# A change to a kernel

A Trainium2 kernel in raw Bass. Each change is traced through the code before it is run; then its result is given, and at the end why.

## The inputs

From the reference program:

~~~python
kernel_name = 'mk_flamingo_gated_d2_seqx_r8_b63ef2'
~~~

The reference program's inputs, by name, type and shape:

~~~text
x: float32 [8, 256, 256]
ctx_2048: float32 [8, 64, 256]
g_xattn: float32 [2]
g_ffn: float32 [2]
L0_xattn_Wq: float32 [256, 256]
L0_xattn_Wg: float32 [256, 256]
L0_xattn_bg: float32 [256]
L0_xattn_Wkv: float32 [512, 256]
L0_xattn_Wo: float32 [256, 256]
L0_ffn_router_w: float32 [8, 256]
L0_ffn_w_gate: float32 [8, 256, 176]
L0_ffn_w_up: float32 [8, 256, 176]
L0_ffn_w_down: float32 [8, 176, 256]
L0_ffn_sw_gate: float32 [256, 704]
L0_ffn_sw_up: float32 [256, 704]
L0_ffn_sw_down: float32 [704, 256]
L0_ffn_shared_gate_w: float32 [256]
L1_xattn_Wq: float32 [256, 256]
L1_xattn_bq: float32 [256]
L1_xattn_Wkv: float32 [256, 512]
L1_xattn_bkv: float32 [512]
L1_xattn_Wp: float32 [256, 256]
L1_xattn_bp: float32 [256]
L1_ffn_router_w: float32 [16, 256]
L1_ffn_gate_w: float32 [16, 176, 256]
L1_ffn_up_w: float32 [16, 176, 256]
L1_ffn_down_w: float32 [16, 256, 176]
L1_ffn_shared_gate_w: float32 [704, 256]
L1_ffn_shared_up_w: float32 [704, 256]
L1_ffn_shared_down_w: float32 [256, 704]
L1_ffn_se_gate_w: float32 [1, 256]
~~~

## The kernel

This version passes the check below. Parts that the changes do not touch are left out, as marked.

~~~python
from contextlib import ExitStack
import concourse.bass as bass
from concourse import mybir
F32 = mybir.dt.float32
F16 = mybir.dt.float16
I32 = mybir.dt.int32
U32 = mybir.dt.uint32
ACT = mybir.ActivationFunctionType
ALU = mybir.AluOpType
AX = mybir.AxisListType.X
P = 128
D = 256
C = D // P
HEADS, HD = 16, 16
MAGIC = 1.5 * 2.0 ** 23
SW = 256.0
LN255 = 5.541263545158426
LN_EPS = 1e-5
Z_EPS = 1e-6
HL = ((0, 0), (0, 1), (1, 0))
class Count:
    def __init__(self, sem, start):
        self.sem, self.start = sem, start
def gated_flamingo(nc, a, out, stage=99):
    T = a["x"].shape[0]
    NT = T // P
    CTX = a["ctxT"].shape[1]
    NB = 8
    TB = T // NB
    SB_ = CTX // NB
    KT = CTX // P
    EI = a["dn0"].shape[1]
    EG = 2 * EI
    EC = EI // 2
    SI = a["sdn0"].shape[0]
    SG = 2 * SI
    SCH = SG // P
    SFULL = SI // P
    SREM = SI - SFULL * P
    E = (a["gu0"].shape[0], a["gu1"].shape[0])
    TOPK = (2, 4)
    NS = tuple((T * TOPK[l] + E[l] * (P - 1)) // P for l in range(2))
    xs = [nc.dram_tensor(f"expert_in_{l}", [NS[l] * P, D], F32, kind="Internal").ap() for l in range(2)]
    ys = [nc.dram_tensor(f"expert_out_{l}", [NS[l] * P, D], F32, kind="Internal").ap() for l in range(2)]
    with ExitStack() as ctx:
        def sb(name, shape, dt=F32):
            return ctx.enter_context(nc.sbuf_tensor("sb_" + name, shape, dt))
        def sem(name):
            return ctx.enter_context(nc.semaphore(name))
        PS = ctx.enter_context(nc.psum_tensor("PS", [P, 8, 512], F32))
        x_sb = sb("x_sb", [P, NT, D])
        idf = sb("idf", [P, P])
# ... lines 53 to 65 left out
        EXP_COLS = 16 * (2 * C * EG + 2 * 2 * D)
# ... lines 67 to 69 left out
        GU = (region[:, half:half + 8 * 4 * EG // 1].rearrange("p (e h c n) -> p e h c n", e=8, h=2, c=C),
              region[:, 0:16 * 4 * EG].rearrange("p (e h c n) -> p e h c n", e=16, h=2, c=C))
        DN = (region[0:EC, half + 8 * 4 * EG:EXP_COLS].rearrange("p (e h c n) -> p e h c n", e=8, h=2, c=2),
# ... lines 73 to 77 left out
        KV = xnT[:, :, :, :].rearrange("p h c t -> p h (c t)").rearrange(
# ... lines 79 to 91 left out
        tgw = sb("tgw", [P, 4])
# ... lines 93 to 130 left out
        def steps(eng, total, unroll, lead, tail, fn):
            rounds = (total - lead - tail) // unroll
            for s in range(lead):
                fn(0, s)
            with eng.Fori(0, rounds) as i:
                for s in range(unroll):
                    fn(i * unroll, lead + s)
            for s in range(lead + rounds * unroll, total):
                fn(0, s)
        def at_least(eng, s, base, n):
            if isinstance(base, int) and base + n <= 0:
                return
            assert isinstance(base, int) or n > 0, "a wait on a register's value has to be positive"
            if isinstance(s, Count):
                s, n = s.sem, n + s.start
            if isinstance(base, int):
                if base + n > 0:
                    eng.wait_ge(s, base + n)
            else:
                eng.wait_ge(s, base + n)
        def meet(eng, n):
            eng.drain().then_inc(phase, 1)
            eng.wait_ge(phase, 3 * n)
        w0f, w1f, ctxf = reg32[:, 0:2560], reg32[:, 2560:4608], reg32[:, 4608:5632]
        rwf = [reg32[:, 5632:5632 + C * 9], reg32[:, 5664:5664 + C * 17]]
        def inside(base, s, lo, hi):
            return not isinstance(base, int) or lo <= base + s < hi
        def bc(ap, n):
            return ap.unsqueeze(len(ap.shape)).broadcast_to(list(ap.shape) + [n])
# ... lines 160 to 169 left out
        def stats(t):
            xt = x_sb[:, t, :] if isinstance(t, int) else x_sb[:, t, :].rearrange("p o d -> p (o d)")
            m = mv[:, t, :] if isinstance(t, int) else mv[:, t, :].rearrange("p o d -> p (o d)")
            nc.vector.bn_stats(bst[:, :], xt)
            nc.vector.drain()
            nc.vector.bn_aggr(mv1[:, :], bst[:, :])
            nc.vector.drain()
            nc.vector.tensor_copy(m, mv1[:, :])
        def stats_end(n):
            nc.vector.drain()
            nc.vector.tensor_scalar(ve[:, :], mv[:, :, 1], LN_EPS, None, ALU.add).then_inc(stats_ready, 1)
        def mm3(out_, lhs, rhs, more=False, begun=False):
            for c in range(C):
                for n, (i, j) in enumerate(HL):
                    last = nc.tensor.matmul(out_, lhs(i, c), rhs(j, c), start=(c == 0 and n == 0 and not begun),
                                            stop=(c == C - 1 and n == 2 and not more))
            return last
        KSH = SFULL + 1
        BLK = T // 512
        def both(name, *first):
            s = sem(name)
            return Count(s, 0), Count(s, first[0])
# ... lines 192 to 225 left out
        def route_pe(pe, l):
            n = E[l] + 1
            for t in range(NT + 1):
# ... lines 229 to 235 left out
                if t >= 1:
# ... lines 237 to 240 left out
                    mm3(PS[:, 2 + (t - 1) % 2, 0:n], lambda i, c: xnT[:, i, c, (t - 1) * P:t * P],
                        lambda j, c: rw[l][:, j, c, :]).then_inc(r_lg[l].sem, 1)
            at_least(pe, r_sel[l], 0, 1)
            cnt = PS[:, 0, 0:(NT + 1) * E[l]]
# ... lines 245 to 251 left out
        def route_act(act, l):
            for t in range(NT):
                at_least(act, r_xT[l], 0, t + 1)
                nc.scalar.activation(xnT[:, 0, :, t * P:(t + 1) * P],
                                     PS[:, t % 2, 0:D].rearrange("p (c n) -> p c n", c=C), ACT.Copy).then_inc(r_xh[l].sem, 1)
            at_least(act, r_shift[l], 0, 1)
            nc.scalar.activation(ex[:, :, 0:E[l]], ex[:, :, 0:E[l]], ACT.Exp)
            nc.scalar.activation(sm[:, 1, :], lg[:, :, E[l]], ACT.Exp, scale=-1.0).then_inc(r_exp[l].sem, 1)
            meet(act, 3 + 5 * l)
        def route_dve(dve, l):
            n, k_ = E[l], TOPK[l]
            dve.wait_ge(rstd_ready, 2 + 2 * l)
            for t in range(NT + 2):
                if t < NT:
                    nc.vector.tensor_scalar(xnf[:, t, :], x_sb[:, t, :], mv[:, t, 0:1], rstd[:, t:t + 1],
                                            ALU.subtract, ALU.mult).then_inc(r_xn[l].sem, 1)
                if 1 <= t <= NT:
                    at_least(dve, r_xh[l], 0, t)
                    s = slice((t - 1) * P, t * P)
                    nc.vector.tensor_tensor(xnT[:, 1, :, s], PS[:, (t - 1) % 2, 0:D].rearrange("p (c n) -> p c n", c=C),
                                            xnT[:, 0, :, s], ALU.subtract).then_inc(r_xl[l].sem, 1)
                if t >= 2:
                    at_least(dve, r_lg[l], 0, t - 1)
# ... lines 275 to 277 left out
            L = lg[:, :, 0:n]
            nc.vector.tensor_reduce(sm[:, 0, :], L, AX, ALU.max)
            dve.drain()
            nc.vector.tensor_tensor(ex[:, :, 0:n], L, bc(sm[:, 0, :], n), ALU.subtract).then_inc(r_shift[l].sem, 1)
            for t in range(0, NT, 4):
                gt = wk1[:, 0:2].rearrange("p a b -> p (a b)")[:, 0:4 * n * n].rearrange("p (t e f) -> p t e f", t=4, e=n)
# ... lines 284 to 296 left out
            R = rank[:, :, 0:n]
            nc.vector.tensor_scalar(selm[:, 0:NT, 0:n], R, float(k_), None, ALU.is_lt).then_inc(r_sel[l].sem, 1)
            at_least(dve, r_exp[l], 0, 1)
            hot = wk1[:, 0:2].rearrange("p a b -> p (a b)")[:, 0:NT * n].rearrange("p (t e) -> p t e", e=n)
# ... lines 301 to 349 left out
        def tile_rows(ap, base, s):
            v = ap.rearrange("(t p) d -> t p d", p=P)
            return v[base + s] if isinstance(base, int) else \
                v[bass.ds(base + s, 1), :, :].rearrange("o p d -> (o p) d")
        def ffn_dma(sp, l):
            at_least(sp, scattered[l], 0, 16 * NT * TOPK[l])
            def slot_tile(base, s):
                u = s % 2
                if inside(base, s, 0, NS[l]):
                    at_least(sp, e_xT[l], base, s - 1)
                    sp.dma_start(xg[:, u, :], tile_rows(xs[l], base, s)).then_inc(e_ld[l][u].sem, 16)
                if inside(base, s, 2, NS[l] + 2):
                    at_least(sp, e_y[l], base, s - 1)
                    sp.dma_start(tile_rows(ys[l], base, s - 2), xg[:, 2 + u, :]).then_inc(e_st[l][u].sem, 16)
            steps(sp, NS[l] + 2, 2, 2, 2, slot_tile)
        def ffn_pool(pl, l):
            at_least(pl, r_slots[l], 0, 1)
            pl.wait_ge(zeroed[l], 16)
            for t in range(NT):
                for k in range(TOPK[l]):
                    nc.gpsimd.indirect_dma_start(xs[l][:, :], bass.IndirectOffsetOnAxis(ap=slotu[:, k, t:t + 1], axis=0),
                                                 xnf[:, t, :], None).then_inc(scattered[l].sem, 16)
            for u in range(2):
                at_least(pl, e_st[l][u], 0, 16 * ((NS[l] + 1 - u) // 2))
# ... lines 374 to 380 left out
        def ffn_pe(pe, l):
# ... lines 382 to 411 left out
            def transposes(base, s):
                at_least(pe, e_ld[l][s % 2], base * 8, 16 * (s // 2 + 1))
                at_least(pe, e_xl[l], base, s - 1)
                for c in range(C):
                    last = nc.tensor.transpose(PS[:, s % 2, c * P:(c + 1) * P], xg[:, s % 2, c * P:(c + 1) * P], idf[:, :])
                last.then_inc(e_xT[l].sem, 1)
            def expert(base, s):
                j = slice(base + s, base + s + 1) if isinstance(base, int) else bass.ds(base + s, 1)
                return pe.value_load(texp[0:1, j], min_val=0, max_val=E[l] - 1)
            def slot_tile(base, s):
                u = s % 2
                if inside(base, s, 0, NS[l]):
# ... lines 424 to 427 left out
                    mm3(PS[:, 2 + u, 0:EG], lambda i, c: wkh[:, u, i * D + c * P:i * D + (c + 1) * P],
                        lambda h, c: GU[l][:, bass.ds(e, 1), h, c, :].rearrange("p o n -> p (o n)")).then_inc(e_gu[l].sem, 1)
                    if inside(base, s, 0, NS[l] - 1):
                        transposes(base, s + 1)
                if inside(base, s, 1, NS[l] + 1):
# ... lines 433 to 437 left out
                    mm3(PS[:, 6 + v, 0:D], lambda i, c: wkh[0:EC, 2 + v, i * D + c * P:i * D + (c + 1) * P],
                        lambda h, c: DN[l][:, bass.ds(e, 1), h, c, :].rearrange("p o n -> p (o n)")).then_inc(e_d[l].sem, 1)
                if inside(base, s, 0, NS[l]):
                    at_least(pe, e_h[l], base, s + 1)
# ... lines 442 to 450 left out
        def blocks(eng, fn):
            fn(0, 0)
            fn(0, 1)
            with eng.Fori(0, BLK - 1) as i:
                for s in range(2, KSH + 2):
                    fn(i, s)
            for s in range(2, KSH + 1):
                fn(BLK - 1, s)
        def ffn_act(act, l):
            def shared_step(base, s):
                u, k, b = s % 2, s % KSH, s // KSH
                q6 = base * KSH
                if inside(base, b, 0, BLK):
                    r = P if k < SFULL else SREM
                    at_least(act, s_gu[l], q6, s + 1)
                    at_least(act, s_h[l], q6, s - 1)
                    nc.scalar.activation(wk1[0:r, u, :], PS[0:r, 2 * u, :], ACT.Silu, scale=1 / SW).then_inc(s_silu[l].sem, 1)
                    at_least(act, s_h[l], q6, s + 1)
                    at_least(act, s_d[l], q6, s - 1)
                    nc.scalar.activation(wkh[0:r, u, :], wk1[0:r, 2 + u, :], ACT.Copy).then_inc(s_hh[l].sem, 1)
            blocks(act, shared_step)
            meet(act, 4 + 5 * l)
            def high_x(base, s):
                at_least(act, e_xT[l], base, s + 1)
                at_least(act, e_gu[l], base, s - 1)
                nc.scalar.activation(wkh[:, s % 2, 0:D], PS[:, s % 2, 0:D], ACT.Copy).then_inc(e_xh[l].sem, 1)
            def slot_tile(base, s):
                u = s % 2
                at_least(act, e_gu[l], base, s + 1)
                at_least(act, e_h[l], base, s - 1)
                nc.scalar.activation(wk1[:, u, 0:EI], PS[:, 2 + u, 0:EI], ACT.Silu, scale=1 / SW).then_inc(e_silu[l].sem, 1)
                if inside(base, s, 0, NS[l] - 1):
                    high_x(base, s + 1)
                at_least(act, e_hT[l], base, s + 1)
                at_least(act, e_d[l], base, s - 1)
                nc.scalar.activation(wkh[0:EC, 2 + u, 0:D], PS[0:EC, 4 + u, 0:D], ACT.Copy).then_inc(e_hh[l].sem, 1)
            high_x(0, 0)
            steps(act, NS[l], 2, 2, 1, slot_tile)
            meet(act, 5 + 5 * l)
        def ffn_dve(dve, l):
            def shared_out(base, b):
                at_least(dve, s_d[l], base * KSH, (b + 1) * KSH)
                for i in range(4):
                    if isinstance(base, int):
                        t = 4 * (base + b) + i
                        xt, g = x_sb[:, t, :], sgate[:, t:t + 1]
                    else:
                        t = bass.ds(base * 4 + (4 * b + i), 1)
                        xt, g = x_sb[:, t, :].rearrange("p o d -> p (o d)"), sgate[:, t]
                    last = nc.vector.scalar_tensor_tensor(xt, PS[:, 4 + i, 0:D], g, xt, ALU.mult, ALU.add)
                last.then_inc(s_accr[l].sem, 1)
            def shared_step(base, s):
# ... lines 503 to 506 left out
                if inside(base, b, 0, BLK):
# ... lines 508 to 515 left out
                    nc.vector.tensor_tensor(wkh[0:r, 2 + u, :], wk1[0:r, 2 + u, :], wkh[0:r, u, :],
                                            ALU.subtract).then_inc(s_hl[l].sem, 1)
            blocks(dve, shared_step)
            shared_out(BLK - 1, 0)
            meet(dve, 4 + 5 * l)
            def low_x(base, s):
                at_least(dve, e_xh[l], base, s + 1)
                at_least(dve, e_gu[l], base, s - 1)
                nc.vector.tensor_tensor(wkh[:, s % 2, D:2 * D], PS[:, s % 2, 0:D], wkh[:, s % 2, 0:D],
                                        ALU.subtract).then_inc(e_xl[l].sem, 1)
            def slot_tile(base, s):
                u = s % 2
# ... lines 528 to 539 left out
                if inside(base, s, 0, NS[l]):
                    at_least(dve, e_hh[l], base, s + 1)
                    at_least(dve, e_d[l], base, s - 1)
                    nc.vector.tensor_tensor(wkh[0:EC, 2 + u, D:2 * D], PS[0:EC, 4 + u, 0:D], wkh[0:EC, 2 + u, 0:D],
                                            ALU.subtract).then_inc(e_hl[l].sem, 1)
            low_x(0, 0)
            steps(dve, NS[l] + 1, 2, 3, 2, slot_tile)
# ... lines 547 to 565 left out
        PAIRS = HEADS // 2
        NQ = NT * PAIRS
        q_row = xn32[:, 0:D]
# ... lines 569 to 571 left out
        q_hl = xn32[:, 4 * D:5 * D].bitcast(F16).rearrange("p (h n) -> p h n", h=2)
        o_hl = xn32[:, 5 * D:6 * D].bitcast(F16).rearrange("p (h n) -> p h n", h=2)
# ... lines 574 to 577 left out
        q_ns = [small[:, 4 + u] for u in range(2)]
        o_sum = [small[:, 6 + u] for u in range(2)]
        h_mx = [small[:, 8 + u, 0:2] for u in range(2)]
        h_nb = [small[:, 10 + u, 0:2] for u in range(2)]
        h_e = [wk1[:, 2 * u:2 * u + 2] for u in range(2)]
        h_p = [wkh[:, 2 * u:2 * u + 2] for u in range(2)]
        h_T = [wkh[:, 4 + 2 * u:6 + 2 * u] for u in range(2)]
        def attn1_keys_pe(pe):
            for m in range(C):
                last = mm3(PS[:, 6 + m, :], lambda i, c: wa1[:, i, c, 2 * D + m * P:2 * D + (m + 1) * P],
                           lambda j, c: ctxT[:, j, c, :])
            last.then_inc(p_v, 1)
            for t in range(KT):
                mm3(PS[:, t, 0:D], lambda i, c: ctxT[:, i, c, t * P:(t + 1) * P],
                    lambda j, c: wa1[:, j, c, D:2 * D]).then_inc(p_k, 1)
            pe.wait_ge(p_vq, 1)
            for m in range(C):
                for t in range(KT):
                    last = nc.tensor.transpose(PS[:, 6 + m, :].bitcast(F16)[:, t * P:(t + 1) * P],
                                               wkh[:, m, t * P:(t + 1) * P], idh[:, :])
            last.then_inc(p_vT, 1)
            for t in range(KT):
# ... lines 600 to 602 left out
                for g in range(4):
                    last = nc.tensor.transpose(PS[:, 4 + t % 2, :].bitcast(F16)[:, g * P:(g + 1) * P],
                                               wkh[:, 4 + t, g * P:(g + 1) * P], idh[:, :])
                last.then_inc(p_kT, 1)
        def attn1_keys_act(act):
            act.wait_ge(p_vT, 1)
            for m in range(C):
                last = nc.scalar.activation(Vi[:, :, m * P:(m + 1) * P],
                                            PS[:, 6 + m, :].bitcast(F16)[:, 0:CTX].rearrange("p (t n) -> p t n", n=P),
                                            ACT.Copy)
            last.then_inc(p_vd, 1)
            act.wait_ge(p_zero, 1)
            for t in range(KT):
                act.wait_ge(p_kT, t + 1)
                for f in range(4):
                    r = slice(32 * f, 32 * (f + 1))
                    last = nc.scalar.activation(Kg[r, :, f, t * P:(t + 1) * P],
                                                PS[r, 4 + t % 2, :].bitcast(F16)[:, 0:4 * P].rearrange("p (g n) -> p g n", n=P),
                                                ACT.Copy)
                last.then_inc(p_kd, 1)
        def quantise(dve, x_, y_, s_, r_, n, scale=1.0):
# ... lines 624 to 630 left out
            if scale != 1.0:
                nc.vector.tensor_scalar(r_, r_, scale, None, ALU.mult)
                dve.drain()
            nc.vector.tensor_tensor(y_.rearrange("p (h d) -> p h d", d=HD), xg_, bc(r_, HD), ALU.mult)
            dve.drain()
        def attn1_keys_dve(dve):
# ... lines 637 to 647 left out
            for m in range(C):
                nc.vector.tensor_scalar(wk1[:, m, :], wk1[:, m, :], sm[:, 7, m:m + 1], MAGIC, ALU.mult, ALU.add)
                dve.drain()
                last = nc.vector.tensor_scalar(wkh[:, m, :], wk1[:, m, :], -MAGIC, None, ALU.add)
            last.then_inc(p_vq, 1)
            for t in range(KT):
                dve.wait_ge(p_k, t + 1)
                kf, ki = wk1[:, 2 + t % 2, 0:D], wk1[:, 2 + t % 2, D:2 * D]
                dve.drain()
                nc.vector.scalar_tensor_tensor(kf, PS[:, t, 0:D], 1 / SW, bk[:, :], ALU.mult, ALU.add)
                dve.drain()
                quantise(dve, kf, ki, sm[:, 8, :], sm[:, 9, :], HEADS)
                nc.vector.tensor_scalar(ki, ki, MAGIC, -MAGIC, ALU.add, ALU.add)
                dve.drain()
                k3 = ki.rearrange("p (h d) -> p h d", d=HD)
                nc.vector.tensor_tensor(k3, k3, bc(sm[:, 8, :], HD), ALU.mult)
                dve.drain()
                kk = wkh[:, 4 + t, :].rearrange("p (h i d) -> p h i d", i=2, d=HD)
                nc.vector.tensor_copy(kk[:, :, 0, :], k3)
                dve.drain()
                nc.vector.tensor_tensor(kk[:, :, 1, :], k3, kk[:, :, 0, :], ALU.subtract).then_inc(p_kq, 1)
        def row_of(base, s, ap):
            if isinstance(base, int):
                return ap[:, base + s]
            v = ap[:, bass.ds(base + s, 1)]
            return v if len(ap.shape) == 2 else v.rearrange("p o d -> p (o d)")
        def attn1_pe(pe):
            attn1_keys_pe(pe)
            meet(pe, 6)
            def queries(tb, ts):
                at_least(pe, q_xn, tb, ts + 1)
                at_least(pe, q_xl, tb, ts)
                for c in range(C):
                    last = nc.tensor.transpose(PS[:, 6, c * P:(c + 1) * P], q_row[:, c * P:(c + 1) * P], idf[:, :])
                last.then_inc(q_xT, 1)
                at_least(pe, q_xl, tb, ts + 1)
                at_least(pe, q_xh, tb, ts + 1)
                mm3(PS[:, 7, 0:D], lambda i, c: q_hl[:, i, c * P:(c + 1) * P],
                    lambda j, c: wa1[:, j, c, 0:D]).then_inc(q_ps, 1)
            def query_transposes(tb, ts):
                at_least(pe, q_int, tb, ts + 1)
                for g in range(4):
                    last = nc.tensor.transpose(PS[:, 7, :].bitcast(F16)[:, g * P:(g + 1) * P],
                                               q_i[:, g * P:(g + 1) * P], idh[:, :])
                last.then_inc(q_T, 1)
            def logits(base, s):
                tb, ts, pair, u = base, s // PAIRS, s % PAIRS, s % 2
                b8 = base * PAIRS
                if pair == 0:
                    at_least(pe, q_ready, tb, ts + 1)
                at_least(pe, h_exp, b8, s - 1)
                at_least(pe, h_max, b8, s - 1)
                for h in range(2):
                    head = 2 * pair + h
                    last = nc.tensor.matmul(PS[:, 2 * u + h, :], q_iT[ts % 2][:, head // 4, :], Kpad[:, head, :],
                                            start=True, stop=True)
                last.then_inc(h_qk, 1)
            def values(base, s):
                b8, u = base * PAIRS, s % 2
                at_least(pe, h_int, b8, s + 1)
                at_least(pe, h_pc, b8, s - 1)
                bank = PS[:, 4 + u, :].bitcast(F16)
                for h in range(2):
                    for k in range(KT):
                        last = nc.tensor.transpose(bank[:, (h * KT + k) * P:(h * KT + k + 1) * P],
                                                   h_p[u][:, h, k * P:(k + 1) * P], idh[:, :])
                last.then_inc(h_pT, 1)
            def weighted(base, s):
                b8, u, pair = base * PAIRS, s % 2, s % PAIRS
                at_least(pe, h_pc, b8, s + 1)
                if pair == 0:
                    at_least(pe, o_norm, base, s // PAIRS)
                pt = h_T[u].rearrange("p a b -> p (a b)")
                for h in range(2):
                    head = 2 * pair + h
                    for k in range(KT):
                        last = nc.tensor.matmul(PS[:, 6, D + head * HD:D + (head + 1) * HD],
                                                pt[:, (h * KT + k) * P:(h * KT + k + 1) * P],
                                                Vi[:, k, head * HD:(head + 1) * HD], start=(k == 0), stop=(k == KT - 1))
                last.then_inc(h_pv, 1)
            def output_transposes(tb, ts):
                at_least(pe, o_norm, tb, ts + 1)
                for c in range(C):
                    last = nc.tensor.transpose(PS[:, 7, c * P:(c + 1) * P], o_n[:, c * P:(c + 1) * P], idf[:, :])
                last.then_inc(o_T, 1)
            def project(tb, ts):
                at_least(pe, o_hi, tb, ts + 1)
                at_least(pe, o_lo, tb, ts + 1)
                at_least(pe, o_x, tb, ts)
                mm3(PS[:, 7, D:2 * D], lambda i, c: o_hl[:, i, c * P:(c + 1) * P],
                    lambda j, c: wa1[:, j, c, 3 * D:4 * D]).then_inc(o_y, 1)
            def step(base, s):
                ts, pair = s // PAIRS, s % PAIRS
                if inside(base * PAIRS, s, 0, NQ):
                    logits(base, s)
                if inside(base * PAIRS, s, 1, NQ + 1):
                    values(base, s - 1)
                if inside(base * PAIRS, s, 2, NQ + 2):
                    weighted(base, s - 2)
                if inside(base, ts, 1, NT + 1):
                    if pair == 2:
                        output_transposes(base, ts - 1)
                    if pair == 3:
                        project(base, ts - 1)
                if inside(base, ts, 0, NT - 1):
                    if pair == 4:
                        queries(base, ts + 1)
                    if pair == 6:
                        query_transposes(base, ts + 1)
            queries(0, 0)
            query_transposes(0, 0)
            tiles(pe, step)
            meet(pe, 7)
        def tiles(eng, step):
            for s in range(2 * PAIRS):
                step(0, s)
            n = (NT - 3) // 2
            with eng.Fori(0, n) as i:
                for s in range(2 * PAIRS, 4 * PAIRS):
                    step(i * 2, s)
            for s in range(2 * PAIRS, (NT - 2 * n) * PAIRS + 4):
                step(2 * n, s)
        def attn1_act(act):
            attn1_keys_act(act)
            meet(act, 6)
            def queries(tb, ts):
                at_least(act, q_xT, tb, ts + 1)
                at_least(act, q_ps, tb, ts)
                nc.scalar.activation(q_hl[:, 0, :], PS[:, 6, 0:D], ACT.Copy).then_inc(q_xh, 1)
            def query_copies(tb, ts):
                at_least(act, q_T, tb, ts + 1)
                nc.scalar.activation(q_iT[ts % 2].rearrange("p g n -> p (g n)"), PS[:, 7, :].bitcast(F16)[:, 0:2 * D],
                                     ACT.Copy).then_inc(q_ready, 1)
            def exponentials(base, s):
                b8, u, pair = base * PAIRS, s % 2, s % PAIRS
                v = (s // PAIRS) % 2
                at_least(act, h_max, b8, s + 1)
                at_least(act, h_int, b8, s - 1)
                for h in range(2):
                    head = 2 * pair + h
                    last = nc.scalar.activation(h_e[u][:, h, :], PS[:, 2 * u + h, :], ACT.Exp, bias=h_nb[u][:, h:h + 1],
                                                scale=q_s[v][:, head:head + 1], accum_out=o_sum[v][:, head:head + 1])
                last.then_inc(h_exp, 1)
            def copies(base, s):
                b8, u = base * PAIRS, s % 2
                at_least(act, h_pT, b8, s + 1)
                at_least(act, h_pv, b8, s - 1)
                nc.scalar.activation(h_T[u].rearrange("p a b -> p (a b)"), PS[:, 4 + u, :].bitcast(F16),
                                     ACT.Copy).then_inc(h_pc, 1)
            def output_high(tb, ts):
                at_least(act, o_T, tb, ts + 1)
                at_least(act, o_y, tb, ts)
                for c in range(C):
                    last = nc.scalar.activation(o_hl[:, 0, c * P:(c + 1) * P], PS[:, 7, c * P:(c + 1) * P], ACT.Copy,
                                                scale=sv[:, c:c + 1])
                last.then_inc(o_hi, 1)
            def step(base, s):
                ts, pair = s // PAIRS, s % PAIRS
                if inside(base * PAIRS, s, 0, NQ):
                    exponentials(base, s)
                if inside(base * PAIRS, s, 1, NQ + 1):
                    copies(base, s - 1)
                if inside(base, ts, 1, NT + 1) and pair == 2:
                    output_high(base, ts - 1)
                if inside(base, ts, 0, NT - 1):
                    if pair == 4:
                        queries(base, ts + 1)
                    if pair == 6:
                        query_copies(base, ts + 1)
            queries(0, 0)
            query_copies(0, 0)
            tiles(act, step)
            meet(act, 7)
        def attn1_dve(dve):
            attn1_keys_dve(dve)
            meet(dve, 6)
            dve.wait_ge(rstd_ready, 3)
            def queries(tb, ts):
                at_least(dve, q_xT, tb, ts)
                nc.vector.tensor_scalar(q_row, row_of(tb, ts, x_sb), row_of(tb, ts, mv)[:, 0:1],
                                        row_of(tb, ts, rstd)[:, 0:1] if not isinstance(tb, int) else rstd[:, tb + ts:tb + ts + 1],
                                        ALU.subtract, ALU.mult).then_inc(q_xn, 1)
            def queries_low(tb, ts):
                at_least(dve, q_xh, tb, ts + 1)
                at_least(dve, q_ps, tb, ts)
                nc.vector.tensor_tensor(q_hl[:, 1, :], PS[:, 6, 0:D], q_hl[:, 0, :], ALU.subtract).then_inc(q_xl, 1)
            def query_integers(tb, ts):
                v = ts % 2
                at_least(dve, q_ps, tb, ts + 1)
                nc.vector.scalar_tensor_tensor(q_f, PS[:, 7, 0:D], 1 / SW, bq[:, :], ALU.mult, ALU.add)
                dve.drain()
                at_least(dve, h_exp, tb * PAIRS, (ts - 1) * PAIRS)
                quantise(dve, q_f, q_t, q_s[v], small[:, 0], HEADS, 0.25)
                nc.vector.tensor_scalar(q_ns[v], q_s[v], -1.0, None, ALU.mult)
                at_least(dve, q_T, tb, ts)
                nc.vector.tensor_scalar(q_i.rearrange("p (h i d) -> p h i d", i=2, d=HD),
                                        q_t.rearrange("p (h d) -> p h d", d=HD).unsqueeze(2).broadcast_to([P, HEADS, 2, HD]),
                                        MAGIC, -MAGIC, ALU.add, ALU.add).then_inc(q_int, 1)
            def maxima(base, s):
                b8, u, pair = base * PAIRS, s % 2, s % PAIRS
                v = (s // PAIRS) % 2
                at_least(dve, h_qk, b8, s + 1)
                at_least(dve, h_exp, b8, s - 1)
                nc.vector.tensor_reduce(h_mx[u], PS[:, 2 * u:2 * u + 2, :], AX, ALU.max)
                dve.drain()
                nc.vector.tensor_tensor(h_nb[u], h_mx[u], q_ns[v][:, 2 * pair:2 * pair + 2], ALU.mult)
                dve.drain()
                nc.vector.tensor_scalar(h_nb[u], h_nb[u], LN255, None, ALU.add).then_inc(h_max, 1)
            def integers(base, s):
                b8, u = base * PAIRS, s % 2
                at_least(dve, h_exp, b8, s + 1)
                at_least(dve, h_pT, b8, s - 1)
                nc.vector.tensor_scalar(h_p[u], h_e[u], MAGIC, -MAGIC, ALU.add, ALU.add).then_inc(h_int, 1)
            def normalised(tb, ts):
                v = ts % 2
                at_least(dve, h_pv, tb * PAIRS, (ts + 1) * PAIRS)
                at_least(dve, o_T, tb, ts)
                nc.vector.reciprocal(small[:, 1], o_sum[v])
                dve.drain()
                nc.vector.tensor_tensor(o_n.rearrange("p (h d) -> p h d", d=HD),
                                        PS[:, 6, D:2 * D].rearrange("p (h d) -> p h d", d=HD), bc(small[:, 1], HD),
                                        ALU.mult).then_inc(o_norm, 1)
            def output_low(tb, ts):
                at_least(dve, o_hi, tb, ts + 1)
                at_least(dve, o_y, tb, ts)
                for c in range(C):
                    last = nc.vector.scalar_tensor_tensor(o_hl[:, 1, c * P:(c + 1) * P], PS[:, 7, c * P:(c + 1) * P],
                                                          sv[:, c:c + 1], o_hl[:, 0, c * P:(c + 1) * P],
                                                          ALU.mult, ALU.subtract)
                last.then_inc(o_lo, 1)
            def update(tb, ts):
                at_least(dve, o_y, tb, ts + 1)
                xt = row_of(tb, ts, x_sb)
                nc.vector.scalar_tensor_tensor(xt, PS[:, 7, D:2 * D], tgw[:, 1:2], xt, ALU.mult, ALU.add)
                dve.drain()
                nc.vector.tensor_tensor(xt, xt, bp[:, :], ALU.add).then_inc(o_x, 1)
                dve.drain()
                nc.vector.bn_stats(bst[:, :], xt)
                dve.drain()
                nc.vector.bn_aggr(mv1[:, :], bst[:, :])
                dve.drain()
                nc.vector.tensor_copy(row_of(tb, ts, mv), mv1[:, :])
            def step(base, s):
                ts, pair = s // PAIRS, s % PAIRS
                if inside(base * PAIRS, s, 0, NQ):
                    maxima(base, s)
                if inside(base * PAIRS, s, 1, NQ + 1):
                    integers(base, s - 1)
                if inside(base, ts, 1, NT + 1):
                    if pair == 2:
                        normalised(base, ts - 1)
                    if pair == 3:
                        output_low(base, ts - 1)
                        update(base, ts - 1)
                if inside(base, ts, 0, NT - 1):
                    if pair == 3:
                        queries(base, ts + 1)
                    if pair == 4:
                        queries_low(base, ts + 1)
                    if pair == 5:
                        query_integers(base, ts + 1)
            queries(0, 0)
            queries_low(0, 0)
            query_integers(0, 0)
            tiles(dve, step)
            stats_end(3)
            meet(dve, 7)
        @block.sync
        def _(sp):
            sp.dma_start(ctxf.rearrange("p (c n) -> p c n", c=C),
                         a["ctxT"].rearrange("(c p) n -> p c n", c=C)).then_inc(ld_ctx, 16)
            sp.dma_start(w0f.rearrange("p (c n) -> p c n", c=C),
                         a["wa0"].rearrange("(c p) n -> p c n", c=C)).then_inc(ld_w0, 16)
            sp.dma_start(x_sb[:, :, :], a["x"].rearrange("(t p) d -> p t d", p=P)).then_inc(ld_x, 16)
            sp.dma_start(g4[:, 0:2], a["g_xattn"].rearrange("(o n) -> o n", o=1).broadcast_to([P, 2])).then_inc(ld_small, 16)
            sp.dma_start(g4[:, 2:4], a["g_ffn"].rearrange("(o n) -> o n", o=1).broadcast_to([P, 2])).then_inc(ld_small, 16)
            for dst, name in ((bq, "bq"), (bk, "bk"), (bp, "bp")):
                sp.dma_start(dst[:, :], a[name].rearrange("(o n) -> o n", o=1).broadcast_to([P, D])).then_inc(ld_small, 16)
            sp.dma_start(bv[:, :], a["bvT"]).then_inc(ld_small, 16)
            sp.dma_start(bg[:, :], a["bgT"]).then_inc(ld_small, 16)
            sp.dma_start(w1f.rearrange("p (c n) -> p c n", c=C),
                         a["wa1"].rearrange("(c p) n -> p c n", c=C)).then_inc(ld_w1, 16)
            for l in range(2):
                sp.dma_start(rwf[l].rearrange("p (c n) -> p c n", c=C),
                             a[f"rw{l}"].rearrange("(c p) n -> p c n", c=C)).then_inc(ld_rw, 16)
            if stage >= 3:
                sp.wait_ge(const_ready, 1)
# ... lines 935 to 937 left out
            def load(slot, rounds, src, cols, rows=P):
                at_least(sp, stg_split[slot], *rounds)
                sp.dma_start(stg[0:rows, slot, 0:cols].rearrange("p (c n) -> p c n", n=src.shape[-1]), src)\
                    .then_inc(stg_loaded[slot], 16)
            def load_layer(l, r0):
# ... lines 943 to 950 left out
                def two_experts(base, s):
                    for k in range(2):
                        e = base * 2 + 2 * s + k if isinstance(base, int) else bass.ds(base * 2 + (2 * s + k), 1)
                        ge = a[f"gu{l}"][e] if isinstance(base, int) else a[f"gu{l}"][e, :, :].rearrange("o h n -> (o h) n")
                        de = a[f"dn{l}"][e] if isinstance(base, int) else a[f"dn{l}"][e, :, :].rearrange("o h n -> (o h) n")
                        load(2 * k, (base, r0 + 2 + s), ge.rearrange("(c p) n -> p c n", c=C), 2 * EG)
                        load(2 * k + 1, (base, r0 + 2 + s), de.rearrange("(c p) n -> p c n", c=2), 2 * D, EC)
# ... lines 958 to 961 left out
            if stage >= 6:
# ... lines 963 to 967 left out
                sp.wait_ge(out_done, 16 * NT)
            else:
                sp.wait_ge(phase, 3 * {0: 1, 1: 2, 2: 3, 3: 5, 4: 7, 5: 8}[stage])
                sp.dma_start(out.rearrange("(t p) d -> p t d", p=P), x_sb[:, :, :]).then_inc(out_done, 16)
                sp.wait_ge(out_done, 16)
        def split_on_pool(pl, slot, seen, cols, hi, lo, rows=P):
            pl.wait_ge(stg_loaded[slot], seen)
            w = stg[0:rows, slot, 0:cols]
            s = swb[0:rows, 0:1].broadcast_to([rows, cols])
            nc.gpsimd.tensor_tensor(hi, w, s, ALU.mult)
            nc.gpsimd.tensor_tensor(w, w, s, ALU.mult)
            pl.drain()
            return nc.gpsimd.tensor_tensor(lo, w, hi, ALU.subtract).then_inc(stg_split[slot], 1)
        def split_layer(pl, l, r0):
            if l == 1:
# ... lines 983 to 1042 left out
        def _(act):
            act.wait_ge(ld_ctx, 16)
            nc.scalar.activation(ctxT[:, 0].rearrange("p c n -> p (c n)"), ctxf, ACT.Copy).then_inc(hi_done, 1)
            act.wait_ge(ld_w0, 16)
            nc.scalar.activation(wa0[:, 0].rearrange("p c n -> p (c n)"), w0f, ACT.Copy, scale=SW).then_inc(hi_done, 1)
            act.wait_ge(ld_w1, 16)
            nc.scalar.activation(wa1[:, 0].rearrange("p c n -> p (c n)"), w1f, ACT.Copy, scale=SW).then_inc(hi_done, 1)
            act.wait_ge(ld_rw, 32)
            for l in range(2):
                nc.scalar.activation(rw[l][:, 0].rearrange("p c n -> p (c n)"), rwf[l], ACT.Copy, scale=SW).then_inc(hi_done, 1)
            act.wait_ge(ld_small, 112)
            nc.scalar.activation(tg[:, :], g4[:, :], ACT.Tanh).then_inc(tg_ready, 1)
            for t in range(KT):
# ... lines 1056 to 1060 left out
                nc.scalar.activation(wk1[:, 2 * u, D:2 * D], PS[:, u, 0:D], ACT.Relu, scale=1 / SW)
                nc.scalar.activation(wkh[:, 2 * u, 0:D], PS[:, u, D:2 * D], ACT.Copy, scale=1 / SW).then_inc(kv_parts, 1)
                act.wait_ge(kv_k, t + 1)
                nc.scalar.activation(wkh[:, 2 * u + 1, 0:D], wk1[:, 2 * u + 1, 0:D], ACT.Copy).then_inc(kv_kh, 1)
                for b in (2 * t, 2 * t + 1):
                    act.wait_ge(sum_f, b + 1)
                    nc.scalar.activation(KV[:, 0, b].rearrange("p m k e -> p (m k e)"), la_t[b % 2],
                                         ACT.Copy).then_inc(sum_hi, 1)
            meet(act, 1)
            if stage >= 1:
                def batch(base, s):
                    u = s % 2
                    if inside(base, s, 0, NB):
                        at_least(act, a_xT, base, s + 1)
                        nc.scalar.activation(la_xh, PS[:, 0, :], ACT.Copy).then_inc(a_xh, 1)
                        at_least(act, a_qg, base, s + 1)
                        at_least(act, a_phi, base, s)
# ... lines 1078 to 1085 left out
                        at_least(act, a_nd, base, s)
                        nc.scalar.activation(la_ph, la_phi, ACT.Copy).then_inc(a_phih, 1)
                    if inside(base, s, 1, NB + 1):
                        at_least(act, a_nd, base, s)
# ... lines 1090 to 1092 left out
                        at_least(act, a_out, base, s - 1)
                        nc.scalar.activation(la_oh, la_og, ACT.Copy).then_inc(a_ogh, 1)
                steps(act, NB + 1, 2, 2, 1, batch)
                meet(act, 2)
# ... lines 1097 to 1107 left out
        def _(dve):
            nc.vector.memset(z_eps[:, :], Z_EPS)
            dve.wait_ge(hi_done, 1)
            nc.vector.tensor_tensor(ctxT[:, 1].rearrange("p c n -> p (c n)"), ctxf,
                                    ctxT[:, 0].rearrange("p c n -> p (c n)"), ALU.subtract).then_inc(lo_done, 1)
            for n, (w, f) in enumerate(((wa0, w0f), (wa1, w1f), (rw[0], rwf[0]), (rw[1], rwf[1]))):
                dve.wait_ge(hi_done, n + 2)
# ... lines 1115 to 1121 left out
            dve.drain()
            nc.vector.tensor_scalar(tg[:, 0:1], tgw[:, 0:1], 0.5, None, ALU.mult).then_inc(tgw_ready, 1)
            dve.wait_ge(const_ready, 2)
            for t in range(KT):
                u = t % 2
                dve.wait_ge(kv_parts, t + 1)
                nc.vector.scalar_tensor_tensor(wk1[:, 2 * u + 1, 0:D], wk1[:, 2 * u, 0:D], 1.0, wk1[:, 2 * u, D:2 * D],
                                               ALU.min, ALU.add).then_inc(kv_k, 1)
                nc.vector.scalar_tensor_tensor(wkh[:, 2 * u, D:2 * D], PS[:, u, D:2 * D], 1 / SW, wkh[:, 2 * u, 0:D],
                                               ALU.mult, ALU.subtract)
                dve.wait_ge(kv_kh, t + 1)
                nc.vector.tensor_tensor(wkh[:, 2 * u + 1, D:2 * D], wk1[:, 2 * u + 1, 0:D], wkh[:, 2 * u + 1, 0:D],
                                        ALU.subtract).then_inc(kv_kl, 1)
                dve.wait_ge(sum_ps, t + 1)
                for b in (2 * t, 2 * t + 1):
# ... lines 1137 to 1148 left out
            if stage >= 1:
                dve.wait_ge(rstd_ready, 1)
                def normalise(base, s):
                    at_least(dve, a_xT, base, s - 1)
                    for i in range(2):
                        row = 2 * (s % 2) + i
                        if isinstance(base, int):
                            t = 2 * (base + s) + i
                            xt, m, r = x_sb[:, t, :], mv[:, t, 0:1], rstd[:, t:t + 1]
                        else:
                            t = bass.ds(base * 2 + (2 * s + i), 1)
                            xt, m, r = x_sb[:, t, :].rearrange("p o d -> p (o d)"), mv[:, t, 0], rstd[:, t]
                        last = nc.vector.tensor_scalar(xnf[:, row, :], xt, m, r, ALU.subtract, ALU.mult)
                    last.then_inc(a_xn, 1)
                def batch(base, s):
                    if inside(base, s, 0, NB):
                        at_least(dve, a_xh, base, s + 1)
                        at_least(dve, a_qg, base, s)
                        nc.vector.tensor_tensor(la_xl, PS[:, 0, :], la_xh, ALU.subtract).then_inc(a_xl, 1)
                        if inside(base, s, 0, NB - 1):
                            normalise(base, s + 1)
                        at_least(dve, a_act, base, s + 1)
                        at_least(dve, a_phih, base, s)
                        nc.vector.scalar_tensor_tensor(la_phi, la_e, 1.0, la_r, ALU.min, ALU.add).then_inc(a_phi, 1)
                        at_least(dve, a_phih, base, s + 1)
                        at_least(dve, a_nd, base, s)
                        nc.vector.tensor_tensor(la_pl, la_phi, la_ph, ALU.subtract).then_inc(a_phil, 1)
                    if inside(base, s, 1, NB + 1):
                        at_least(dve, a_den, base, s)
# ... lines 1178 to 1185 left out
                        at_least(dve, a_out, base, s - 1)
                        nc.vector.tensor_tensor(la_ol, la_og, la_oh, ALU.subtract).then_inc(a_ogl, 1)
                        at_least(dve, a_out, base, s)
                        b = base + (s - 1) if isinstance(base, int) else None
# ... lines 1190 to 1219 left out
            def keys_values(t):
                last = mm3(PS[:, t % 2, :], lambda i, c: ctxT[:, i, c, t * P:(t + 1) * P],
                           lambda j, c: wa0[:, j, c, 2 * D:4 * D])
                last.then_inc(kv_ps, 1)
# ... lines 1224 to 1247 left out
                    def front_t():
                        at_least(pe, a_xn, base, s + 1)
                        at_least(pe, a_xl, base, s)
                        for i in range(2):
                            for c in range(C):
                                last = nc.tensor.transpose(PS[:, 0, c * TB + i * P:c * TB + (i + 1) * P],
                                                           xnf[:, 2 * (s % 2) + i, c * P:(c + 1) * P], idf[:, :])
                        last.then_inc(a_xT, 1)
# ... lines 1256 to 1302 left out
_INS = ["x", "ctxT", "wa0", "wa1", "rw0", "rw1", "gu0", "gu1", "dn0", "dn1", "sgu0", "sgu1", "sdn0", "sdn1",
# ... lines 1304 to 1329 left out
def kernel(**inputs):
# ... lines 1331 to 1335 left out
    aps = {k: nc.dram_tensor(k, v.shape, _mybir.dt.from_np(v.dtype), kind="ExternalInput").ap()
           for k, v in arrays.items()}
    shape = inputs["x"].shape
    out = nc.dram_tensor("out", (shape[0] * shape[1], shape[2]), _mybir.dt.float32, kind="ExternalOutput").ap()
# ... lines 1340 to 1343 left out
~~~

## The check

Each version is built for the chip and then run in the instruction-level simulator with its race detector on. The run must end, and the outputs must be finite and agree with the reference within bounds. A version can fail by a data race, a semaphore race, a deadlock, NaN or inf, wrong values, a read of memory that it has not written, or a refusal by the build. The simulator fills memory that was never written with NaN and refuses most reads of bytes that still belong to an earlier tile.

## Change 1, to the kernel above

~~~diff
--- before.py
+++ after.py
@@ -676,12 +676,12 @@
             meet(pe, 6)
             def queries(tb, ts):
                 at_least(pe, q_xn, tb, ts + 1)
-                at_least(pe, q_xl, tb, ts)
+                at_least(pe, o_x, tb, ts - 2)
                 for c in range(C):
-                    last = nc.tensor.transpose(PS[:, 6, c * P:(c + 1) * P], q_row[:, c * P:(c + 1) * P], idf[:, :])
+                    last = nc.tensor.transpose(PS[:, 7, c * P:(c + 1) * P], q_row[:, c * P:(c + 1) * P], idf[:, :])
                 last.then_inc(q_xT, 1)
+            def query_products(tb, ts):
                 at_least(pe, q_xl, tb, ts + 1)
-                at_least(pe, q_xh, tb, ts + 1)
                 mm3(PS[:, 7, 0:D], lambda i, c: q_hl[:, i, c * P:(c + 1) * P],
                     lambda j, c: wa1[:, j, c, 0:D]).then_inc(q_ps, 1)
             def query_transposes(tb, ts):
@@ -727,35 +727,39 @@
                 last.then_inc(h_pv, 1)
             def output_transposes(tb, ts):
                 at_least(pe, o_norm, tb, ts + 1)
+                at_least(pe, q_ready, tb, min(ts + 3, NT - tb) if isinstance(tb, int) else ts + 3)
                 for c in range(C):
                     last = nc.tensor.transpose(PS[:, 7, c * P:(c + 1) * P], o_n[:, c * P:(c + 1) * P], idf[:, :])
                 last.then_inc(o_T, 1)
             def project(tb, ts):
                 at_least(pe, o_hi, tb, ts + 1)
                 at_least(pe, o_lo, tb, ts + 1)
-                at_least(pe, o_x, tb, ts)
-                mm3(PS[:, 7, D:2 * D], lambda i, c: o_hl[:, i, c * P:(c + 1) * P],
+                mm3(PS[:, 7, 0:D], lambda i, c: o_hl[:, i, c * P:(c + 1) * P],
                     lambda j, c: wa1[:, j, c, 3 * D:4 * D]).then_inc(o_y, 1)
             def step(base, s):
                 ts, pair = s // PAIRS, s % PAIRS
-                if inside(base * PAIRS, s, 0, NQ):
-                    logits(base, s)
+                if inside(base * PAIRS, s, 0, NQ - 1):
+                    logits(base, s + 1)
                 if inside(base * PAIRS, s, 1, NQ + 1):
                     values(base, s - 1)
                 if inside(base * PAIRS, s, 2, NQ + 2):
                     weighted(base, s - 2)
+                if inside(base, ts, 0, NT - 1):
+                    if pair == 0:
+                        queries(base, ts + 1)
+                    if pair == 2:
+                        query_products(base, ts + 1)
+                    if pair == 4:
+                        query_transposes(base, ts + 1)
                 if inside(base, ts, 1, NT + 1):
-                    if pair == 2:
+                    if pair == 5:
                         output_transposes(base, ts - 1)
-                    if pair == 3:
+                    if pair == 6:
                         project(base, ts - 1)
-                if inside(base, ts, 0, NT - 1):
-                    if pair == 4:
-                        queries(base, ts + 1)
-                    if pair == 6:
-                        query_transposes(base, ts + 1)
             queries(0, 0)
+            query_products(0, 0)
             query_transposes(0, 0)
+            logits(0, 0)
             tiles(pe, step)
             meet(pe, 7)
         def tiles(eng, step):
@@ -765,7 +769,7 @@
             with eng.Fori(0, n) as i:
                 for s in range(2 * PAIRS, 4 * PAIRS):
                     step(i * 2, s)
-            for s in range(2 * PAIRS, (NT - 2 * n) * PAIRS + 4):
+            for s in range(2 * PAIRS, (NT - 2 * n + 1) * PAIRS):
                 step(2 * n, s)
         def attn1_act(act):
             attn1_keys_act(act)
@@ -773,7 +777,7 @@
             def queries(tb, ts):
                 at_least(act, q_xT, tb, ts + 1)
                 at_least(act, q_ps, tb, ts)
-                nc.scalar.activation(q_hl[:, 0, :], PS[:, 6, 0:D], ACT.Copy).then_inc(q_xh, 1)
+                nc.scalar.activation(q_hl[:, 0, :], PS[:, 7, 0:D], ACT.Copy).then_inc(q_xh, 1)
             def query_copies(tb, ts):
                 at_least(act, q_T, tb, ts + 1)
                 nc.scalar.activation(q_iT[ts % 2].rearrange("p g n -> p (g n)"), PS[:, 7, :].bitcast(F16)[:, 0:2 * D],
@@ -807,13 +811,13 @@
                     exponentials(base, s)
                 if inside(base * PAIRS, s, 1, NQ + 1):
                     copies(base, s - 1)
-                if inside(base, ts, 1, NT + 1) and pair == 2:
+                if inside(base, ts, 0, NT - 1):
+                    if pair == 1:
+                        queries(base, ts + 1)
+                    if pair == 5:
+                        query_copies(base, ts + 1)
+                if inside(base, ts, 1, NT + 1) and pair == 6:
                     output_high(base, ts - 1)
-                if inside(base, ts, 0, NT - 1):
-                    if pair == 4:
-                        queries(base, ts + 1)
-                    if pair == 6:
-                        query_copies(base, ts + 1)
             queries(0, 0)
             query_copies(0, 0)
             tiles(act, step)
@@ -830,7 +834,7 @@
             def queries_low(tb, ts):
                 at_least(dve, q_xh, tb, ts + 1)
                 at_least(dve, q_ps, tb, ts)
-                nc.vector.tensor_tensor(q_hl[:, 1, :], PS[:, 6, 0:D], q_hl[:, 0, :], ALU.subtract).then_inc(q_xl, 1)
+                nc.vector.tensor_tensor(q_hl[:, 1, :], PS[:, 7, 0:D], q_hl[:, 0, :], ALU.subtract).then_inc(q_xl, 1)
             def query_integers(tb, ts):
                 v = ts % 2
                 at_least(dve, q_ps, tb, ts + 1)
@@ -850,9 +854,10 @@
                 at_least(dve, h_exp, b8, s - 1)
                 nc.vector.tensor_reduce(h_mx[u], PS[:, 2 * u:2 * u + 2, :], AX, ALU.max)
                 dve.drain()
-                nc.vector.tensor_tensor(h_nb[u], h_mx[u], q_ns[v][:, 2 * pair:2 * pair + 2], ALU.mult)
-                dve.drain()
-                nc.vector.tensor_scalar(h_nb[u], h_nb[u], LN255, None, ALU.add).then_inc(h_max, 1)
+                for h in range(2):
+                    last = nc.vector.tensor_scalar(h_nb[u][:, h:h + 1], h_mx[u][:, h:h + 1],
+                                                   q_ns[v][:, 2 * pair + h:2 * pair + h + 1], LN255, ALU.mult, ALU.add)
+                last.then_inc(h_max, 1)
             def integers(base, s):
                 b8, u = base * PAIRS, s % 2
                 at_least(dve, h_exp, b8, s + 1)
@@ -878,7 +883,7 @@
             def update(tb, ts):
                 at_least(dve, o_y, tb, ts + 1)
                 xt = row_of(tb, ts, x_sb)
-                nc.vector.scalar_tensor_tensor(xt, PS[:, 7, D:2 * D], tgw[:, 1:2], xt, ALU.mult, ALU.add)
+                nc.vector.scalar_tensor_tensor(xt, PS[:, 7, 0:D], tgw[:, 1:2], xt, ALU.mult, ALU.add)
                 dve.drain()
                 nc.vector.tensor_tensor(xt, xt, bp[:, :], ALU.add).then_inc(o_x, 1)
                 dve.drain()
@@ -896,15 +901,16 @@
                 if inside(base, ts, 1, NT + 1):
                     if pair == 2:
                         normalised(base, ts - 1)
-                    if pair == 3:
+                    if pair == 6:
                         output_low(base, ts - 1)
+                    if pair == 7:
                         update(base, ts - 1)
                 if inside(base, ts, 0, NT - 1):
+                    if pair == 0:
+                        queries(base, ts + 1)
+                    if pair == 1:
+                        queries_low(base, ts + 1)
                     if pair == 3:
-                        queries(base, ts + 1)
-                    if pair == 4:
-                        queries_low(base, ts + 1)
-                    if pair == 5:
                         query_integers(base, ts + 1)
             queries(0, 0)
             queries_low(0, 0)
~~~

### Trace

1. Hunks in order.
- PE `queries`: transposes move from bank 6 to bank 7 columns 0:D; the `q_xl` wait gives way to `o_x >= tb+ts-2`. The product becomes `query_products`, without its `q_xh` wait.
- PE `output_transposes`: new `q_ready` wait. `project`: bank 7 D:2D becomes 0:D, and its `o_x` wait goes.
- PE `step`: logits run one pair ahead; queries at pairs 0/2/4, output at 5/6. The prologue gains `query_products(0, 0)` and `logits(0, 0)`.
- `tiles`: tail end becomes `(NT - 2*n + 1) * PAIRS` for all three engines.
- ACT: `queries` reads bank 7, at pair 1; `query_copies` at 5; `output_high` at 6.
- DVE: `queries_low` and `update` read bank 7 0:D; `maxima` uses two fused `tensor_scalar`; queries at 0, low at 1, integers at 3, `output_low` at 6, `update` at 7.

2. Bank 7 in one middle tile ts (query ts+1, output ts-1), use by use. PE `queries(ts+1)` writes after `q_xn >= ts+2` and `o_x >= ts-1`. The `o_x` value ts-1 comes from `update(ts-2)`, whose bank read is drained before the incrementing `tensor_tensor`. ACT reads after `q_xT >= ts+2`; DVE reads after `q_xh >= ts+2`, so the two readers do not overlap in the bank. PE `query_products` waits `q_xl >= ts+2`. DVE `query_integers` reads after `q_ps`; `query_transposes` waits `q_int`; ACT copies after `q_T`.

3. Output half of the same tile. `output_transposes(ts-1)` waits `q_ready >= ts+2`, which is `query_copies(ts+1)`. ACT `output_high` reads after `o_T`, DVE `output_low` after `o_hi`, `project` writes after both `o_hi` and `o_lo`, `update` reads after `o_y`. Every change of owner carries a semaphore. The PSUM page of the Trainium skill makes any two engines in one bank and quadrant a collision, even at disjoint columns; this serial chain leaves no pair overlapping.

4. Does the first tile lack the `o_x` guard? `queries(0,0)`: n=-2, skipped. Banks 6 and 7 were used by the keys phase, closed by `meet(pe, 6)`. `queries(0,1)` at s=0: n=-1, skipped; the preceding bank-7 reader is `query_copies(0)`, and `logits(0,0)` waits `q_ready >= 1` earlier on PE. `queries(0,2)` at s=8: n=0, skipped; `logits(0,8)`, issued at s=7, waited `q_ready >= 2`. Guarded in each case.

5. Does the last tile lack it? At ts=NT-1 no `queries` runs, so no `o_x` wait precedes `output_transposes(NT-2)`. Its waits are `o_norm >= NT-1` and `q_ready >= NT`. `normalised(NT-2)` sits at DVE step 8(NT-1)+2, while `update(NT-3)`, the last bank-7 reader, sits at step 8(NT-1)-1 on the same DVE queue, with drains after its read. Thus `o_norm` follows that read. At ts=NT the same holds: `update(NT-2)` at step 8NT-1, `normalised(NT-1)` at 8NT+2. The removed `o_x` wait in `project` is covered likewise.

6. Is the dropped `q_xh` wait needed for `q_hl[:, 0]`? `q_xl` is incremented by a DVE instruction issued after `at_least(dve, q_xh, tb, ts + 1)`, and that instruction itself reads the ACT half. The order passes through transitively. Overwriting `q_hl` for the next tile waits `q_ps >= ts` on both ACT and DVE.

7. Logits one ahead: at step s, `logits(s+1)` waits `h_exp >= s` and `h_max >= s`, that is pair s-1, the former user of banks 2u and 2u+1. With s+1=8, u=0: banks 0 and 1, previous user pair 6, waits of 7. Correct. `q_iT[ts % 2]`: `query_copies(ts+1)` overwrites the buffer of tile ts-1 after `q_T >= ts+2`, whose PE transposes follow all of tile ts-1's logits; PE matmuls complete in program order according to the tensor-engine page. In the loop, s+1=32 gives ts=4 with an even base, so parity holds.

8. Cycle hunt over tile 1 (s=8..15).
- s=8: DVE runs maxima(8), integers(7), then `queries(2)`; PE has logits(8) from s=7, so `q_xn` reaches 3. PE values(7) needs integers(7), available.
- s=9: PE queries precede; ACT exp(9), copies(8) needs values(8) in PE step 9, which needs integers(8) before `queries_low` on DVE. ACT then gives `q_xh`, DVE `q_xl`.
- s=10: PE weighted(8), a pair 0, needs `o_norm >= 1`: DVE `normalised(0)` at step 10 needs `h_pv >= 8`, from weighted(7) at PE step 9. maxima(10) needs logits(10), issued at PE step 9. Then `query_products(2)` has its `q_xl`.
- s=11, 12: `query_integers(2)` after `q_ps >= 3` and `h_exp >= 8`; `query_transposes(2)` after `q_int`.
- s=13: ACT copies(12) needs values(12), earlier in PE step 13 than `output_transposes`; `query_copies(2)` then gives `q_ready = 3`, exactly the wait.
- s=14: ACT `output_high`, DVE `output_low`, PE `project`; copies(13) needs values(13), before `project`.
- s=15: `update(0)`; logits(16) needs `q_ready >= 3`, already there.
No wait points at something later on its own chain.

9. Loop bounds. `n = (NT-3)//2`; loop tiles reach 2n+1, so `output_transposes` reaches wait 2n+3 <= NT, which `q_ready` can reach. Register waits need positive n: `o_x` gets ts-2 with ts=3,4, giving 1 and 2. Tail: base 2n, ts through NT-2n, so tile NT runs pairs 0 to 7; `project` (6) and `update` (7) for NT-1 both run. With an integer base, `min(ts + 3, NT - tb)` caps the wait at NT. `logits` stops at NQ-1 through `inside(..., 0, NQ - 1)`.

10. `maxima`: `q_ns[v]` as pointer scalar, LN255 immediate, in and out [P,1] fp32. The form matches `sm[:, 7, m:m+1], MAGIC` and the Vector page allows a [P,1] scalar beside an immediate. `h_mx` is drained before use; `q_ns` was written at pair 3 of the preceding tile, with the same drain in between. The two writes go to separate columns, so no drain is needed between them; `h_max` rides the second on a strict-FIFO engine. Overwriting `h_nb[u]` waits `h_exp >= s-1`, after pair s-2. Arithmetic remains multiply then add in fp32.

11. Other SBUF reuse. `q_row`: DVE waits `q_xT >= ts`. `q_s[v]`: `h_exp >= (ts-1)*8` covers its readers; `quantise` is partly left out but unchanged. `o_n`: waits `o_T`. `o_hl`: waits `o_y`. `update` writes x and mv rows of ts-1, queries read rows of ts+1; `stats_end` drains after the last update.

12. Weighing: no fault emerged. The riskiest access is `output_transposes(NT-2)` into bank 7 with no direct `o_x` wait, closed by `at_least(pe, o_norm, tb, ts + 1)` through DVE order. The forecast is a pass, with remaining doubt about how the checker follows transitive order.

Verdict before the run: it passes the check (chance of passing: 90 in 100).

### Result

The version passed the check.

## Why change 1 passed

A near version failed with a data race:

~~~text
PsumBankConflict: PSUM bank conflict (core 0): Activation READ(PS) and the earlier PE WRITE(PS) both use PSUM bank 6, partitions 0-31, and nothing orders them: the earlier instruction is PE instruction #2085 and engine Activation is only synchronized with PE instructions through #2077.
Prior Instruction I-7110 :  PE Matmult out=[dt.float32@PS_set+3568:[[4096, 128], [1, 16]]] in=[dt.float16@sb_Vi_set+1008:[[1024, 128], [1, 16]], dt.float16@sb_wkh_set+3968:[[4096, 128], [1, 128]]] start_tensor_calc=False stop_tensor_calc=True tile_size=(128, 128) tile_position=(0, 0)  update:S[h_pv]++1
[cut]
~~~

From that version to this one (the hunks that bear on the fault; 3 others are left out):

~~~diff
--- before.py
+++ after.py
@@ -677,7 +677,7 @@
             def queries(tb, ts):
                 at_least(pe, q_xn, tb, ts + 1)
-                at_least(pe, q_xl, tb, ts)
+                at_least(pe, o_x, tb, ts - 2)
                 for c in range(C):
-                    last = nc.tensor.transpose(PS[:, 6, c * P:(c + 1) * P], q_row[:, c * P:(c + 1) * P], idf[:, :])
+                    last = nc.tensor.transpose(PS[:, 7, c * P:(c + 1) * P], q_row[:, c * P:(c + 1) * P], idf[:, :])
                 last.then_inc(q_xT, 1)
             def query_products(tb, ts):
@@ -778,5 +778,5 @@
                 at_least(act, q_xT, tb, ts + 1)
                 at_least(act, q_ps, tb, ts)
-                nc.scalar.activation(q_hl[:, 0, :], PS[:, 6, 0:D], ACT.Copy).then_inc(q_xh, 1)
+                nc.scalar.activation(q_hl[:, 0, :], PS[:, 7, 0:D], ACT.Copy).then_inc(q_xh, 1)
             def query_copies(tb, ts):
                 at_least(act, q_T, tb, ts + 1)
@@ -835,5 +835,5 @@
                 at_least(dve, q_xh, tb, ts + 1)
                 at_least(dve, q_ps, tb, ts)
-                nc.vector.tensor_tensor(q_hl[:, 1, :], PS[:, 6, 0:D], q_hl[:, 0, :], ALU.subtract).then_inc(q_xl, 1)
+                nc.vector.tensor_tensor(q_hl[:, 1, :], PS[:, 7, 0:D], q_hl[:, 0, :], ALU.subtract).then_inc(q_xl, 1)
             def query_integers(tb, ts):
                 v = ts % 2
~~~

The riskiest point is the query round trip, which this change spreads over several steps. PE transposes at pair 0, ACT copies at pair 1, DVE subtracts after `q_xh`, and only at pair 2 does `query_products` wait for `q_xl`. Meanwhile `weighted` keeps writing bank 6.

The near version kept the transposes and both readers in bank 6. Its message names an Activation read against a PE matmul at offset 3568. That is 6*512 + 256 + 240, so head 15, the last matmul of pair 7 in `weighted`. PE issues it at pair 1, after the `q_xT` increment, and nothing orders ACT's read with it. The message as shown prints only the prior instruction, but the reader is `queries` on ACT: among ACT's PSUM reads after `meet(act, 6)` in the printed code, only its old line with `PS[:, 6, 0:D]` touches bank 6. The code shows that PE has no wait on ACT's read before that `weighted`; the PSUM page and the message supply the rule that disjoint columns of one bank and quadrant still conflict.

Before the change the pairing was safe because PE waited for `q_xl` and `q_xh` right after the transposes, before any further `weighted`.

Here `PS[:, 7, c * P:(c + 1) * P]` moves the round trip away. Bank 7 then holds queries and output in turn, joined by `at_least(pe, o_x, tb, ts - 2)` and the `q_ready` wait in `output_transposes`.

On a chip. No chip run of this version is shown, and a pass in the simulator leaves that open.

The trace in hindsight. The forecast was right. Steps 2, 3 and 5 decided it, by following bank 7 through every owner, including the last tile without `queries`. The trace did not ask why the transposes had to leave bank 6; step 8 met `weighted` only in the cycle hunt. Now bank 6 has `weighted` and the DVE read in `normalised`, ordered by `h_pv` and `o_norm`. The pass settles step 12's doubt about transitive order for this checker: the ACT half of `q_hl` reaches PE through `q_xl`. Step 11's `q_s` claim leaned on `quantise`, whose body is partly left out.

To carry over. When a blocking PE round trip through PSUM is split across pipeline steps, list every PE write issued between the transposes and the later wait, and check that none falls in the bank ACT or DVE is still reading. If the data moves to another bank, check both hand-overs there, including the last tile.
